# A change to a kernel

A Trainium2 kernel in raw Bass. Each change is traced through the code before it is run; then its result is given, and at the end why.

## The inputs

From the reference program:

~~~python
kernel_name = 'mk_seq_preln_d2_jaxref_r8_9a6016'
~~~

The reference program's inputs, by name, type and shape:

~~~text
L0_attn_x: float32 [16, 256, 128]
L0_attn_Wq: float32 [8, 8]
L0_attn_Wk: float32 [8, 8]
L0_attn_Wv: float32 [8, 8]
L0_attn_Wu: float32 [128, 128]
L0_attn_bu: float32 [128]
L0_ffn_gate_weight: float32 [8, 128]
L0_ffn_w1: float32 [8, 512, 128]
L0_ffn_b1: float32 [8, 512]
L0_ffn_w2: float32 [8, 128, 512]
L0_ffn_b2: float32 [8, 128]
L1_attn_Wq: float32 [128, 128]
L1_attn_Wk: float32 [128, 128]
L1_attn_Wv: float32 [128, 128]
L1_attn_Wproj: float32 [128, 128]
L1_attn_alpha_raw: float32 [16]
L1_attn_beta_raw: float32 [16]
L1_ffn_w_gate: float32 [352, 128]
L1_ffn_w_up: float32 [352, 128]
L1_ffn_w_down: float32 [128, 352]
~~~

## The kernel

This version passes the check below. Parts that the changes do not touch are left out, as marked.

~~~python
from contextlib import ExitStack
import numpy as np
import concourse.bass as bass
from concourse import mybir
F32 = mybir.dt.float32
F32R = mybir.dt.float32r
BF16 = mybir.dt.bfloat16
I32 = mybir.dt.int32
ALU = mybir.AluOpType
ACT = mybir.ActivationFunctionType
AX = mybir.AxisListType
P = 128
B, T, D = 16, 256, 128
TOK = B * T
NT = TOK // P
# ... lines 16 to 25 left out
INTER = 352
BLK = 16
LNCH = 4
LNT = NT // LNCH
# ... lines 30 to 54 left out
def known(n, *values):
    return isinstance(n, int) and n in values
class Tally:
    def __init__(self, engine, sem):
        self.engine, self.sem, self.n, self.loop, self.per = engine, sem, 0, None, 0
    def done(self, instruction):
        instruction.then_inc(self.sem, 1)
# ... lines 62 to 64 left out
    def wait(self):
        self.engine.wait_ge(self.sem, self.value())
    def step(self, instruction):
        self.done(instruction)
        self.wait()
    def enter(self, i, per):
        self.loop, self.per, self.start = i, per, self.n
# ... lines 72 to 74 left out
def build(nc, t, stages=9):
    ctx = ExitStack()
    with ctx:
# ... lines 78 to 82 left out
        x = sb("x", [P, NT, D])
        xnT = sb("xnT", [P, TOK])
        halves = sb("halves", [P, NT, 6])
        def col(k):
            return const[:, C_COL + k:C_COL + k + 1]
        def stage(name):
            s = ExitStack()
            return s, (lambda n, shape, dt=F32: s.enter_context(nc.sbuf_tensor(f"{name}_{n}", shape, dt))), \
                (lambda n: s.enter_context(nc.semaphore(f"{name}_{n}")))
        def measure(dve, tile, n):
# ... lines 93 to 99 stand in the diff
                mv = sbl("mv", [P, NT, 2])
                dev = sbl("dev", [P, NT])
# ... lines 102 to 108 stand in the diff
                    @block.sync
                    def _(sp):
                        sync(sp)
                    @block.vector
                    def _(dve):
                        v = Tally(dve, chain)
                        def moments(c):
                            if arrived is not None:
                                dve.wait_ge(arrived[c], 16)
                                for u in range(c * LNT, (c + 1) * LNT):
                                    v.done(dve.bn_stats(halves[:, u, :], x[:, u, :]))
                                v.wait()
                            for u in range(c * LNT, (c + 1) * LNT):
                                last = dve.bn_aggr(mv[:, u, :], halves[:, u, :])
                            last.then_inc(measured, 1)
                        def scales(c):
                            at = slice(c * LNT, (c + 1) * LNT)
                            dve.wait_ge(rooted, c + 1)
                            v.step(dve.reciprocal(inv[:, at], dev[:, at]))
                            dve.scalar_tensor_tensor(out=off[:, at], in0=mv[:, at, 0], scalar=-1.0, in1=inv[:, at],
                                                     op0=ALU.mult, op1=ALU.mult).then_inc(scaled, 1)
                            if c >= 2:
                                dve.wait_ge(turned, c - 1)
                            for k in range(NA, LNT):
                                u = c * LNT + k
                                last = dve.tensor_scalar(xn[:, c % 2, k, :], x[:, u, :], mv[:, u, 0:1],
                                                         inv[:, u:u + 1], ALU.subtract, ALU.mult)
                            last.then_inc(normed_b, 1)
                        def store(c):
                            dve.wait_ge(turned, c + 1)
                            at = (c * LNT + 4) * P
                            dve.tensor_copy(xnT[:, at:at + 512], bank[(2 * c + 1) % 4][:, :]).then_inc(stored_b, 1)
                        if arrived is not None:
                            vector(dve)
                        moments(0)
                        for c in range(LNCH):
                            if arrived is None and when[2] == c:
                                vector(dve)
                            if c + 1 < LNCH:
                                moments(c + 1)
                            scales(c)
# ... lines 150 to 157 stand in the diff
                    @block.scalar
                    def _(act):
                        def root(c):
                            at = slice(c * LNT, (c + 1) * LNT)
                            act.wait_ge(measured, c + 1)
                            act.activation(dev[:, at], mv[:, at, 1], ACT.Sqrt, bias=col(EPSC)).then_inc(rooted, 1)
                        def norm(c):
                            act.wait_ge(scaled, c + 1)
                            if c >= 2:
                                act.wait_ge(turned, c - 1)
                            for k in range(NA):
                                u = c * LNT + k
                                last = act.activation(xn[:, c % 2, k, :], x[:, u, :], ACT.Identity,
                                                      bias=off[:, u:u + 1], scale=inv[:, u:u + 1])
                            last.then_inc(normed_a, 1)
                        def store(c):
                            act.wait_ge(turned, c + 1)
                            at = c * LNT * P
                            act.activation(xnT[:, at:at + 512], bank[2 * c % 4][:, :], ACT.Identity).then_inc(stored_a, 1)
                        if when[1] == 0:
                            scalar(act)
                        root(0)
                        for c in range(LNCH):
                            if c > 0 and when[1] == c:
                                scalar(act)
                            if c + 1 < LNCH:
                                root(c + 1)
                            norm(c)
# ... lines 186 to 191 stand in the diff
                            if when[0] == c:
                                tensor(pe)
                            if quantize is None:
                                pe.wait_ge(normed_a, c + 1)
                                pe.wait_ge(normed_b, c + 1)
                            else:
                                pe.wait_ge(quantized, c + 1)
                            if c >= 2:
                                pe.wait_ge(stored_a, c - 1)
                                pe.wait_ge(stored_b, c - 1)
                            for k in range(LNT):
                                last = pe.transpose(bank[(2 * c + k // 4) % 4][:, (k % 4) * P:(k % 4 + 1) * P],
                                                    xn[:, c % 2, k, :], ident)
                            last.then_inc(turned, 1)
        def loads(engine, sem, pairs):
            for dst, src in pairs:
                engine.dma_start(dst, src).then_inc(sem, 16)
        def end():
            s, _, sem = stage("end")
            with s:
                written = sem("written")
                with nc.Block() as block:
                    @block.sync
                    def _(sp):
                        out = t["out"].rearrange("b (u p) d -> p (b u) d", p=P)
                        for c in range(LNCH):
                            sp.dma_start(out[:, c * LNT:(c + 1) * LNT, :],
                                         x[:, c * LNT:(c + 1) * LNT, :]).then_inc(written, 16)
                        sp.wait_ge(written, 16 * LNCH)
# ... lines 221 to 227 left out
        s, sba, sem = stage("att")
        with s:
# ... lines 230 to 240 left out
            s_in, s_pe, s_dve = sem("in"), sem("prep_pe"), sem("prep_dve")
            x_in = [sem(f"x_in{c}") for c in range(LNCH)]
            def sync(sp):
# ... lines 244 to 249 left out
                for c in range(LNCH):
                    sp.dma_start(x[:, c * LNT:(c + 1) * LNT, :], xt[:, c * LNT:(c + 1) * LNT, :]).then_inc(x_in[c], 16)
                for dst, src in ((b1n[:, :], t["L0_ffn_b1"].rearrange("e (c p) -> (e c) p", p=P)),
# ... lines 253 to 255 left out
                    sp.dma_start(dst, src).then_inc(w_in, 16)
# ... lines 257 to 302 left out
            (v_full, vt_ready, vt_full, va_ready, qk_full, part, qk_ready, s_full, max_done, m_ready, mt_full, qm_ready,
             st_full, p_ready, p_used, u_ready, ut_full, yn_ready, yt_full, ynT_ready, out_full, x_done, zero, chain,
             pchain, top_done) = (
                sem(n) for n in ("v_full vt_ready vt_full va_ready qk_full part qk_ready s_full max_done m_ready "
# ... lines 307 to 314 left out
            def after(engine, signal, count):
                if not isinstance(count, int) or count > 0:
                    engine.wait_ge(signal, count)
            with nc.Block() as block:
                @block.tensor
                def _(pe):
# ... lines 321 to 333 left out
                    def scores(b, par, g, r):
# ... lines 335 to 337 left out
                        rows = slice(32 * r, 32 * r + 24)
# ... lines 339 to 349 left out
                    def scores_t(b, par, g, r):
# ... lines 351 to 353 left out
                        rows = slice(32 * r, 32 * r + 26)
# ... lines 355 to 373 left out
                    def turn_outputs(b, u):
                        if u == 0:
                            pe.wait_ge(u_ready, b * 2 + 2)
# ... lines 377 to 392 left out
                    def phase(b, par, _=None):
                        first, final = isinstance(b, int) and b == 0, isinstance(b, int) and b > 0
                        for g in range(G):
                            n = b * G + g
                            for r in range(R):
# ... lines 398 to 401 left out
                                if r == 1 and not final:
                                    pe.wait_ge(qk_ready, n + 4)
                                    if g == 0 and not first:
                                        pe.wait_ge(x_done, b)
# ... lines 406 to 456 left out
                    pe.wait_ge(x_done, B)
# ... lines 458 to 461 left out
                def _(act):
# ... lines 463 to 471 left out
                    def split(n, g):
                        act.wait_ge(qk_full, n + 1)
                        after(act, qk_ready, n - 1)
                        act.activation(tmp[:, g % 2, 0, :], bank[1][:, 0:T], ACT.Identity, scale=col(QSGN))
                        act.activation(tmp[:, g % 2, 1, :], bank[1][:, T:2 * T], ACT.Identity, bias=col(KBIAS),
                                       scale=col(KSGN)).then_inc(part, 1)
                    def store_outputs(b, half):
# ... lines 479 to 481 left out
                        act.activation(usb[:, 2 * half:2 * half + 2, :].rearrange("p g t -> p (g t)"),
                                       bank[6 + half][:, :], ACT.Identity).then_inc(u_ready, 1)
                    def phase(b, par, _=None):
                        first, final = isinstance(b, int) and b == 0, isinstance(b, int) and b > 0
                        for g in range(G):
                            for r in range(R):
                                h = g * R + r
                                if r == 1 and not final:
                                    split(b * G + (g + 4), g)
                                act.wait_ge(st_full, b * H + h + 1)
                                after(act, p_used, b * H + h - 3)
                                s = bank[4 + r % 2]
                                act.activation(prob[:, r, :], s[:, 0:3 * P], ACT.Exp).then_inc(p_ready, 1)
                                if r == 0 and g == 0 and not final:
                                    store_v(b + 1)
                                elif r == 0 and g == 2 and not final:
                                    store_va(b + 1, 1 - par)
                                elif r == 2 and g == 0 and not first:
                                    store_outputs(b - 1, 1)
                                elif r == 2 and g == 2:
                                    store_outputs(b, 0)
# ... lines 503 to 510 left out
                def _(pool):
                    v = Tally(pool, pchain)
                    def columns(n, g):
                        heads = slice(g * R, (g + 1) * R)
                        pool.wait_ge(top_done, n + 1)
                        ones = const[:, C_ONES:C_ONES + 2 * R].rearrange("p (u r) -> p u r", u=2)
                        v.step(pool.tensor_tensor(mh[:, :, heads], mx[:, 1:3, heads], ones, ALU.mult))
                        m4 = mcols[:, :, g, :].rearrange("p u (r c) -> p u r c", r=R)
                        pool.tensor_tensor(m4[:, :, :, 25], mx[:, 1:3, heads], mh[:, :, heads].bitcast(F32),
                                           ALU.subtract)
                        pool.tensor_copy(m4[:, :, :, 24], mh[:, :, heads].bitcast(F32)).then_inc(m_ready, 1)
                    pool.memset(mcols[:, :, :, :], 0.0).then_inc(zero, 1)
                    pool.wait_ge(zero, 4)
                    with pool.Fori(0, B) as b:
                        v.enter(b, G)
                        for g in range(G):
                            columns(b * G + g, g)
                        v.leave(B)
                @block.vector
                def _(dve):
                    v = Tally(dve, chain)
                    def join(n, par, g):
# ... lines 533 to 536 left out
                        dve.scalar_tensor_tensor(out=ks[:, par, g, :], in0=bank[1][:, T:2 * T], scalar=col(KKEEP),
                                                 in1=tmp[:, g % 2, 1, :].bitcast(F32), op0=ALU.mult,
                                                 op1=ALU.add).then_inc(qk_ready, 1)
# ... lines 540 to 547 left out
                    def with_max(n, par, g):
                        dve.wait_ge(mt_full, n + 1)
                        after(dve, st_full, (n - 1) * R)
                        dve.tensor_tensor(qm[:, g % 2, :], bank[0][:, 0:T], qs[:, par, g, :].bitcast(F32),
                                          ALU.add).then_inc(qm_ready, 1)
                    def divide(b, u):
# ... lines 554 to 556 left out
                        dve.tensor_tensor(yn[:, u, :, :], ut[:, :, 0:DH],
                                          rden[:, u, :].unsqueeze(2).broadcast_to((P, H, DH)),
                                          ALU.mult).then_inc(yn_ready, 1)
# ... lines 560 to 562 left out
                    def add(b):
                        dve.wait_ge(out_full, b + 1)
                        xt = x[:, bass.ts(b, 2), :]
                        dve.tensor_tensor(xt, bank[1][:, 0:2 * D].rearrange("p (u d) -> p u d", u=2), xt,
                                          ALU.add).then_inc(x_done, 1)
                        dve.wait_ge(x_done, b + 2)
                        measure(dve, b * 2, 2)
                    def phase(b, par, loop=None):
# ... lines 571 to 595 left out
                    dve.memset(rden[:, :, :], 0.0).then_inc(x_done, 1)
                    dve.wait_ge(x_done, 1)
# ... lines 598 to 621 left out
        s, sbf, sem = stage("ffn")
        with s:
# ... lines 624 to 674 left out
            with sg:
# ... lines 676 to 690 left out
                l_full, xh_ready, counted, summed, g_ready, gt_full, gt_stored, chain = (
                    semg(n) for n in "l_full xh_ready counted summed g_ready gt_full gt_stored chain".split())
                with nc.Block() as block:
                    @block.tensor
                    def _(pe):
                        for k in range(NT):
                            last = pe.matmul(bank[0][:, k * E:(k + 1) * E], xnT[:, k * P:(k + 1) * P], gwT[:, :],
                                             start=True, stop=True)
                        last.then_inc(l_full, 1)
                        def total(n, width):
                            pe.wait_ge(counted, n)
                            pe.matmul(bank[1][:, 0:width], const[:, C_ONES:C_ONES + P], count[:, 0:width], start=True,
                                      stop=True).then_inc(summed, 1)
                        total(1, 1)
                        with pe.Fori(0, 15) as i:
                            total(i + 2, 3)
                        total(17, 1)
                        pe.wait_ge(g_ready, 1)
                        for k in range(NT // 4):
                            if k >= 4:
                                pe.wait_ge(gt_stored, k - 3)
                            for j in range(4):
                                last = pe.transpose(bank[2 + k % 4][0:2 * E, j * P:(j + 1) * P], parts[:, 4 * k + j, :],
                                                    ident)
                            last.then_inc(gt_full, 1)
                    @block.scalar
                    def _(act):
                        for c in range(LNCH):
                            part = slice(c * LNT * P, (c + 1) * LNT * P)
                            act.activation(xh[:, part], xnT[:, part], ACT.Identity).then_inc(xh_ready, 1)
                        for k in range(NT // 4):
                            act.wait_ge(gt_full, k + 1)
                            act.activation(gT[:, k * 512:(k + 1) * 512], bank[2 + k % 4][0:2 * E, :],
                                           ACT.Identity).then_inc(gt_stored, 1)
                    @block.vector
                    def _(dve):
# ... lines 727 to 774 left out
            NB = 512
            NI = TOK // NB
# ... lines 777 to 779 left out
            hid, gs, gated = (w1n[:, at:at + 4 * n, :].rearrange("p (n a) d -> p n (a d)", n=n)
                              for at, n in ((0, 4), (16, 2), (24, 2)))
            acc = w2n[:, 0, :]
            spare = sbf("spare", [P, 6])
            FREE_H, FREE_Y, FREE_G, FREE_A, FREE_X = 4, 2, 1, 1, 1
            h_full, hid_ready, hh_ready, hl_ready, h_used, g_full, gs_ready, y_full, y_used, acc_done, a_full, x_added, chain = (
# ... lines 786 to 790 left out
            def blocks(engine, phase, *rest):
                with engine.Fori(0, NI - 1) as tb:
                    phase(tb, False, *rest)
                phase(NI - 1, True, *rest)
            with nc.Block() as block:
                @block.tensor
                def _(pe):
# ... lines 798 to 819 left out
                    def phase(tb, final):
                        for k, (b, n) in enumerate(chunks(tb, final)):
                            hidden(b, n)
                            down(tb, k)
                        if final:
                            for n in range(NCH - LAG, NCH):
                                down(tb, n)
                        pe.wait_ge(acc_done, tb + 1)
                        pe.wait_ge(x_added, tb + 1)
                        for k in range(4):
                            last = pe.transpose(bank[7][:, k * P:(k + 1) * P], acc[:, k * P:(k + 1) * P], ident)
                        last.then_inc(a_full, 1)
# ... lines 832 to 835 left out
                def _(act):
# ... lines 837 to 850 left out
                    def phase(tb, final):
                        for b, n in chunks(tb, final):
                            gelu(b, n)
                            high(b, n)
# ... lines 855 to 859 left out
                def _(dve):
# ... lines 861 to 865 left out
                    def combine(tb, e):
# ... lines 867 to 871 left out
                        dve.scalar_tensor_tensor(out=to, in0=bank[4 + e % 2][:, :], scalar=b2T[:, e:e + 1],
                                                 in1=gs[:, e % 2, :], op0=ALU.add, op1=ALU.mult).then_inc(y_used, 1)
                        if e >= 1:
                            dve.wait_ge(y_used, tb * E + (e + 1 + FREE_Y))
                            add = dve.tensor_tensor(acc[:, :], acc[:, :], gated[:, e % 2, :], ALU.add)
                            if e == E - 1:
                                add.then_inc(acc_done, 1)
                            else:
                                v.step(add)
                    def add(tb):
                        dve.wait_ge(a_full, tb + (1 + FREE_A))
                        xt = x[:, bass.ts(tb, 4), :]
                        dve.tensor_tensor(xt, bank[7][:, :].rearrange("p (u d) -> p u d", u=4), xt,
                                          ALU.add).then_inc(x_added, 1)
                        dve.wait_ge(x_added, tb + (1 + FREE_X))
                        measure(dve, tb * 4, 4)
                    def phase(tb, final):
                        for k, (b, n) in enumerate(chunks(tb, final)):
                            if k == NCH - 1:
                                combine(tb, E - 1)
                                add(tb)
                            elif k % CH == CH - 1:
                                combine(tb, k // CH)
                            low(b, n)
                        if final:
                            combine(tb, E - 1)
                            add(tb)
                    dve.memset(acc[:, :], 0.0).then_inc(hid_ready, FREE_H)
                    for k, (signal, free) in enumerate(((hl_ready, FREE_H), (h_used, FREE_H), (gs_ready, FREE_G),
                                                        (y_used, FREE_Y), (a_full, FREE_A), (x_added, FREE_X))):
                        dve.memset(spare[:, k:k + 1], 0.0).then_inc(signal, free)
# ... lines 903 to 912 left out
        s, sbt, sem = stage("delta")
        with s:
            TB = 16
            SUB = 4
            NS = TB // SUB
            NB = 512
# ... lines 919 to 926 left out
            w_in, turned, stored, rates_full, sig, chain = (
                sem(n) for n in "w_in turned stored rates_full sig chain".split())
# ... lines 929 to 958 left out
            sp_, sbp, _ = stage("deltap")
            with sp_:
                ksq = sbp("ksq", [P, 2, NB])
                norm = sbp("norm", [P, 2, NB])
                inv = sbp("inv", [P, 2, NB])
# ... lines 964 to 966 left out
                (k_full, k_sq, n_full, rooted, v_full, v_ready, q_full, q_ready, k_ready, pk_ready, pq_ready, pp_full,
                 g_ready, h_ready, tri_ready, tri_used, zero, chain) = (
                    sem(n) for n in ("k_full k_sq n_full rooted v_full v_ready q_full q_ready k_ready pk_ready "
                                     "pq_ready pp_full g_ready h_ready tri_ready tri_used zero chain2").split())
                NC = TOK // NB
                def after(engine, signal, count):
                    if count > 0:
                        engine.wait_ge(signal, count)
                def steps_of(a, c):
                    return a[:, c * NB:(c + 1) * NB].rearrange("p (n t) -> p t n", t=SUB)
                with nc.Block() as block:
                    @block.tensor
                    def _(pe):
                        def products(c):
# ... lines 981 to 983 left out
                            rows = prod[:, c % 2].rearrange("p a k n -> p (a k n)")
# ... lines 985 to 1008 left out
                    def _(act):
                        def store_products(c):
# ... lines 1011 to 1021 left out
                            act.activation(hq[:, 2:NP, at], bank[7][:, :].rearrange("p (k n) -> p k n", k=4),
                                           ACT.Identity).then_inc(h_ready, 1)
# ... lines 1024 to 1028 left out
                        for c in range(NC):
# ... lines 1030 to 1038 left out
                            act.activation(qT[:, c * NB:(c + 1) * NB], bank[3][:, :], ACT.Identity).then_inc(q_ready, 1)
# ... lines 1040 to 1043 left out
                    def _(dve):
                        v = Tally(dve, chain)
                        def lower(c):
# ... lines 1047 to 1051 left out
                            dve.tensor_tensor(g[:, 2:5:2, :], g[:, 2:5:2, :], cc, ALU.add).then_inc(tri_ready, 1)
                        for c in range(NC):
# ... lines 1054 to 1056 left out
                            dve.tensor_tensor(kn[:, c * NB:(c + 1) * NB], bank[c % 2][:, :], inv[:, c % 2, :],
                                              ALU.mult).then_inc(k_ready, 1)
# ... lines 1059 to 1069 left out
                    def _(pool):
                        pool.memset(tri[:, :, :, :, :], 0.0).then_inc(zero, 1)
                        pool.wait_ge(zero, 1)
                        def spread(c):
                            pool.wait_ge(tri_ready, c + 1)
                            nb = NB // T
# ... lines 1076 to 1080 left out
                        for c in range(NC):
                            pool.wait_ge(k_ready, c + 1)
                            pool.wait_ge(q_ready, c + 1)
# ... lines 1084 to 1114 left out
            (r_full, k_in, q_in, b_in, blk_done, mq_ready, ys_full, ys_read, zero, chain, p_full, added) = (
                sem(n) for n in "r_full k_in q_in b_in blk_done mq_ready ys_full ys_read zero3 chain3 p_full added".split())
            def blocks(engine, phase):
                with engine.Fori(0, (NBLK - 2) // 2) as i:
                    for k in range(2):
                        phase(i * 2 + (k + 1), i * (2 * TB) + (k + 1) * TB, (k + 1) % 2)
            with nc.Block() as block:
                @block.tensor
                def _(pe):
                    def spread(n, t0):
                        for m in range(8):
# ... lines 1126 to 1129 left out
                            rows = (kview if m < 4 else qview)[:, :, bass.ds(t0, TB)]
                            for j in range(2):
                                last = pe.matmul(bank[m % 4][:, j * NBT:(j + 1) * NBT], sel[:, 2 * (m % 4) + j, :],
                                                 rows, start=True, stop=True)
                            last.then_inc(r_full, 1)
                    def sum_y(n):
                        pe.wait_ge(mq_ready, n + 1)
                        rows = mq[:, :, :, :].rearrange("p t b e -> p e (t b)")
# ... lines 1138 to 1164 left out
                def _(act):
# ... lines 1166 to 1199 left out
                def _(pool):
# ... lines 1201 to 1223 left out
                def _(dve):
                    v = Tally(dve, chain)
                    v.step(dve.memset(state[:, 0, 0, :, :], 0.0))
                    def steps(n, _, par):
# ... lines 1228 to 1231 left out
                        for k in range(NS):
                            ops = 9 if not (last and k == NS - 1) else 6
                            for op in range(ops):
                                for half in range(2):
# ... lines 1236 to 1241 left out
                                    if ready[half] is not None:
                                        dve.wait_ge(chain, ready[half])
# ... lines 1244 to 1268 left out
                                    else:
                                        if k == NS - 1 and half == 0 and not first:
                                            dve.wait_ge(mq_ready, n)
                                        ins = dve.tensor_tensor(nxt, now, delta[:, half], ALU.add)
# ... lines 1273 to 1278 left out
                    with dve.Fori(0, (NBLK - 2) // 2) as i:
                        v.enter(i, 2 * (NS * 9 * 2 - 1))
# ... lines 1281 to 1284 left out
                    for k in range(NT // 4):
                        dve.wait_ge(p_full, k + 1)
                        xt = x[:, 4 * k:4 * k + 4, :]
                        dve.tensor_tensor(xt, bank[5 + k % 2][:, :].rearrange("p (u d) -> p u d", u=4), xt,
                                          ALU.add).then_inc(added, 1)
                        dve.wait_ge(added, k + 1)
                        measure(dve, 4 * k, 4)
        if stages < 4:
            return end()
        s, sbq, sem = stage("fp4")
        with s:
            KC = [(0, P), (P, P), (2 * P, INTER - 2 * P)]
            wgn = sbq("wgn", [P, 2, 3, D])
            wdn = sbq("wdn", [P, INTER])
# ... lines 1299 to 1328 stand in the diff
                for k, n in enumerate(("gate", "up")):
                    w = t["L1_ffn_w_" + n]
                    pairs += [(wgn[0:m, k, j, :], w[at:at + m, :]) for j, (at, m) in enumerate(KC)]
                loads(sp, w_in, pairs + [(wdn[:, :], t["L1_ffn_w_down"])])
            def vector(dve):
                v = Tally(dve, chain)
# ... lines 1335 to 1343 stand in the diff
                dve.wait_ge(turned, 3)
                dve.tensor_copy(wdT[:, 0:2, :].rearrange("p a d -> p (a d)"), bank[6][:, 0:2 * D])
                dve.tensor_copy(wdT[0:KC[2][1], 2, :], bank[6][0:KC[2][1], 2 * D:3 * D]).then_inc(stored, 1)
            def tensor(pe):
                for k in range(2):
                    pe.wait_ge(w_q, k + 1)
                    for j, (at, m) in enumerate(KC):
                        last = pe.transpose(bank[4 + k][:, at:at + m], wgn[0:m, k, j, :], ident[0:m, 0:m])
                    last.then_inc(turned, 1)
                pe.wait_ge(w_q, 3)
# ... lines 1354 to 1360 stand in the diff
            silu = sbq("silu", [P, 4, INTER])
# ... lines 1362 to 1369 stand in the diff
                        phase(i * 2 + (k + 1), (k + 1) % 2)
            with nc.Block() as block:
                @block.tensor
                def _(pe):
                    def expand(n, par):
                        pe.wait_ge(x_ready, n + 1)
                        for k in range(4):
                            if not known(n, 0) or k >= 2:
                                pe.wait_ge(gu_ready, n * 4 + (k - 1))
                            for j in range(2):
                                last = pe.matmul(bank[2 * (k % 2) + j][:, 0:INTER], xs[:, par, k * P:(k + 1) * P],
                                                 wgT[:, j, :], start=True, stop=True)
                            last.then_inc(gu_full, 1)
                    def turn(n, par):
                        pe.wait_ge(q_ready, n + 1)
                        if not known(n, 0):
                            pe.wait_ge(hT_ready, n * 3)
                        for j, (at, m) in enumerate(KC):
                            for k in range(4):
                                last = pe.transpose(bank[4 + j][0:m, k * P:(k + 1) * P], hid[:, par, k, at:at + m],
                                                    ident)
                            last.then_inc(t_full, 1)
                    def contract(n):
                        pe.wait_ge(hT_ready, n * 3 + 3)
                        if not known(n, 0):
                            pe.wait_ge(x_done, n)
                        for k in range(4):
                            for j, (at, m) in enumerate(KC):
                                last = pe.matmul(bank[7][:, k * D:(k + 1) * D], hT[0:m, j, k * P:(k + 1) * P],
                                                 wdT[0:m, j, :], start=(j == 0), stop=(j == 2))
                        last.then_inc(d_full, 1)
                    def phase(n, par):
                        expand(n + 1, 1 - par)
                        turn(n, par)
                        contract(n)
                    expand(0, 0)
                    phase(0, 0)
                    blocks(pe, phase)
                    turn(NI - 1, 1)
                    contract(NI - 1)
                @block.scalar
                def _(act):
                    def gates(n):
                        for k in range(4):
                            act.wait_ge(gu_full, n * 4 + (k + 1))
                            if not known(n, 0):
                                act.wait_ge(h_ready, n * 4 + (k - 3))
                            act.activation(silu[:, k, :], bank[2 * (k % 2)][:, 0:INTER], ACT.Silu)
                            act.activation(up[:, k, :], bank[2 * (k % 2) + 1][:, 0:INTER],
                                           ACT.Identity).then_inc(gu_ready, 1)
                    def store(n):
                        if not known(n, 0):
                            act.wait_ge(d_full, n)
                        for j, (at, m) in enumerate(KC):
                            act.wait_ge(t_full, n * 3 + (j + 1))
                            act.activation(hT[0:m, j, :], bank[4 + j][0:m, :], ACT.Identity).then_inc(hT_ready, 1)
                    def phase(n, par):
                        gates(n + 1)
                        store(n)
                    gates(0)
                    phase(0, 0)
                    blocks(act, phase)
                    store(NI - 1)
                @block.gpsimd
                def _(pool):
                    def fetch(n, par):
                        if isinstance(n, int):
                            at = slice(n * NB, (n + 1) * NB)
                        else:
                            pool.wait_ge(gu_full, n * 4 - 4)
                            at = bass.ts(n, NB)
                        pool.tensor_copy(xs[:, par, :], xnT[:, at]).then_inc(x_ready, 1)
                    def gate(n, par):
# ... lines 1443 to 1462 stand in the diff
                        dve.tensor_tensor(xt, bank[7][:, :].rearrange("p (u d) -> p u d", u=4), xt,
# ... lines 1464 to 1476 stand in the diff
                @block.sync
                def _(sp):
                    out = t["out"].rearrange("b (u p) d -> p (b u) d", p=P)
                    with sp.Fori(0, NI) as i:
                        sp.wait_ge(x_done, i + 1)
                        sp.dma_start(out[:, bass.ts(i, 4), :], x[:, bass.ts(i, 4), :]).then_inc(written, 16)
                    sp.wait_ge(written, 16 * NI)
_INS = ["L0_attn_x", "L0_attn_Wq", "L0_attn_Wk", "L0_attn_Wv", "L0_attn_Wu", "L0_attn_bu", "L0_ffn_gate_weight",
        "L0_ffn_w1", "L0_ffn_b1", "L0_ffn_w2", "L0_ffn_b2", "L1_attn_Wq", "L1_attn_Wk", "L1_attn_Wv",
        "L1_attn_Wproj", "L1_attn_alpha_raw", "L1_attn_beta_raw", "L1_ffn_w_gate", "L1_ffn_w_up", "L1_ffn_w_down"]
def kernel(**inputs):
    import concourse.bacc as bacc
    from concourse.bass_utils import run_bass_kernel_spmd
    nc = bacc.Bacc("TRN2", target_bir_lowering=False, num_devices=1)
    arrays = {f"in_{n}": np.ascontiguousarray(inputs[n]) for n in _INS}
    arrays["in_const"] = constants()
    t = {n[3:]: nc.dram_tensor(n, a.shape, mybir.dt.from_np(a.dtype), kind="ExternalInput").ap()
         for n, a in arrays.items()}
    t["out"] = nc.dram_tensor("out_x", (B, T, D), F32, kind="ExternalOutput").ap()
# ... lines 1496 to 1498 left out
~~~

## The check

Each version is built for the chip and then run in the instruction-level simulator with its race detector on. The run must end, and the outputs must be finite and agree with the reference within bounds. A version can fail by a data race, a semaphore race, a deadlock, NaN or inf, wrong values, a read of memory that it has not written, or a refusal by the build. The simulator fills memory that was never written with NaN and refuses most reads of bytes that still belong to an earlier tile.

## Change 1, to the kernel above

~~~diff
--- before.py
+++ after.py
@@ -93,7 +93,7 @@
             for u in range(n):
                 at = bass.ds(tile + u, 1)
                 dve.bn_stats(halves[:, at, :].rearrange("p a s -> p (a s)"), x[:, at, :].rearrange("p a d -> p (a d)"))
-        def layernorm(name, sync, tensor, scalar, vector, when=(0, 0, 0), quantize=None, arrived=None):
+        def layernorm(name, sync, tensor, scalar, vector, when=(0, 0, 0), quantize=None, rescale=None, arrived=None):
             s, sbl, sem = stage(name)
             with s:
                 xn = sbl("xn", [P, 2, LNT, D])
@@ -102,7 +102,8 @@
                 inv = sbl("inv", [P, NT])
                 off = sbl("off", [P, NT])
                 measured, rooted, scaled = sem("measured"), sem("rooted"), sem("scaled")
-                normed_a, normed_b, quantized = sem("normed_a"), sem("normed_b"), sem("quantized")
+                normed_a, normed_b = sem("normed_a"), sem("normed_b")
+                units_ready, quantized = sem("units_ready"), sem("quantized")
                 turned, stored_a, stored_b, chain = sem("turned"), sem("stored_a"), sem("stored_b"), sem("chain")
                 NA = 4
                 with nc.Block() as block:
@@ -150,8 +151,9 @@
                             if quantize is not None:
                                 dve.wait_ge(normed_a, c + 1)
                                 dve.wait_ge(normed_b, c + 1)
-                                quantize(dve, v, xn[:, c % 2].rearrange("p k d -> p (k d)"), LNT * D).then_inc(quantized, 1)
-                                dve.wait_ge(quantized, c + 1)
+                                quantize(dve, v, xn[:, c % 2].rearrange("p k d -> p (k d)"), LNT * D,
+                                         c % 2).then_inc(units_ready, 1)
+                                dve.wait_ge(units_ready, c + 1)
                             if c >= 1:
                                 store(c - 1)
                         store(LNCH - 1)
@@ -186,6 +188,12 @@
                             if c >= 1:
                                 store(c - 1)
                         store(LNCH - 1)
+                    @block.gpsimd
+                    def _(pool):
+                        for c in range(LNCH if rescale is not None else 0):
+                            pool.wait_ge(units_ready, c + 1)
+                            rescale(pool, xn[:, c % 2].rearrange("p k d -> p (k d)"), LNT * D,
+                                    c % 2).then_inc(quantized, 1)
                     @block.tensor
                     def _(pe):
                         for c in range(LNCH):
@@ -1299,30 +1307,34 @@
             wgT = sbq("wgT", [P, 2, INTER])
             wdT = sbq("wdT", [P, 3, D])
             QMAX = 4 * INTER
-            qmax = sbq("qmax", [P, QMAX // BLK])
+            qmax = sbq("qmax", [P, 2, QMAX // BLK])
             qinv = sbq("qinv", [P, QMAX // BLK])
-            qx = sbq("qx", [P, QMAX])
+            qx = sbq("qx", [P, 2, QMAX])
             qp = sbq("qp", [P, QMAX])
             qt = sbq("qt", [P, QMAX])
-            def quantize(dve, v, data, n):
+            def rescale(engine, data, n, par):
+                blocks = data.rearrange("p (k c) -> p k c", c=BLK)
+                return engine.tensor_tensor(blocks, qx[:, par, 0:n].rearrange("p (k c) -> p k c", c=BLK),
+                                            qmax[:, par, 0:n // BLK].unsqueeze(2).broadcast_to((P, n // BLK, BLK)),
+                                            ALU.mult)
+            def quantize(dve, v, data, n, par):
                 nb = n // BLK
                 blocks = data.rearrange("p (k c) -> p k c", c=BLK)
-                top, inv = qmax[:, 0:nb], qinv[:, 0:nb]
+                top, inv, qu = qmax[:, par, 0:nb], qinv[:, 0:nb], qx[:, par, 0:n]
                 wide = lambda a: a.unsqueeze(2).broadcast_to((P, nb, BLK))
-                q3 = qx[:, 0:n].rearrange("p (k c) -> p k c", c=BLK)
+                q3 = qu.rearrange("p (k c) -> p k c", c=BLK)
                 v.step(dve.tensor_reduce(top, blocks, AX.X, ALU.max, apply_absolute_value=True))
                 v.step(dve.tensor_scalar(top, top, 1.0 / 6.0, 1e-12, ALU.mult, ALU.max))
                 v.step(dve.reciprocal(inv, top))
                 v.step(dve.scalar_tensor_tensor(out=q3, in0=blocks, scalar=1.0 - 2.0 ** -22, in1=wide(inv),
                                                 op0=ALU.mult, op1=ALU.mult))
-                v.step(dve.tensor_scalar(qt[:, 0:n].bitcast(I32), qx[:, 0:n].bitcast(I32), 0x7F800000, None,
+                v.step(dve.tensor_scalar(qt[:, 0:n].bitcast(I32), qu.bitcast(I32), 0x7F800000, None,
                                          ALU.bitwise_and))
                 v.step(dve.tensor_scalar(qp[:, 0:n], qt[:, 0:n], 1.0, None, ALU.max))
                 v.step(dve.scalar_tensor_tensor(out=qt[:, 0:n], in0=qp[:, 0:n], scalar=1.5 * 2.0 ** 22,
-                                                in1=qx[:, 0:n], op0=ALU.mult, op1=ALU.add))
-                v.step(dve.scalar_tensor_tensor(out=qx[:, 0:n], in0=qp[:, 0:n], scalar=-1.5 * 2.0 ** 22,
-                                                in1=qt[:, 0:n], op0=ALU.mult, op1=ALU.add))
-                return dve.tensor_tensor(blocks, q3, wide(top), ALU.mult)
+                                                in1=qu, op0=ALU.mult, op1=ALU.add))
+                return dve.scalar_tensor_tensor(out=qu, in0=qp[:, 0:n], scalar=-1.5 * 2.0 ** 22,
+                                                in1=qt[:, 0:n], op0=ALU.mult, op1=ALU.add)
             w_in, w_q, turned, stored, chain = (sem(n) for n in "w_in w_q turned stored chain".split())
             def sync(sp):
                 pairs = []
@@ -1335,9 +1347,13 @@
                 v.step(dve.memset(wgn[96:P, :, 2, :], 0.0))
                 dve.wait_ge(w_in, 16 * 7)
                 for k in range(2):
-                    quantize(dve, v, wgn[:, k, :, :].rearrange("p j d -> p (j d)"), 3 * D).then_inc(w_q, 1)
+                    rows = wgn[:, k, :, :].rearrange("p j d -> p (j d)")
+                    v.step(quantize(dve, v, rows, 3 * D, 0))
+                    rescale(dve, rows, 3 * D, 0).then_inc(w_q, 1)
                     dve.wait_ge(w_q, k + 1)
-                quantize(dve, v, wdn[:, :], INTER).then_inc(w_q, 1)
+                v.step(quantize(dve, v, wdn[:, :], INTER, 0))
+                rescale(dve, wdn[:, :], INTER, 0).then_inc(w_q, 1)
+                dve.wait_ge(w_q, 3)
                 for k in range(2):
                     dve.wait_ge(turned, k + 1)
                     dve.tensor_copy(wgT[:, k, :], bank[4 + k][:, 0:INTER]).then_inc(stored, 1)
@@ -1354,7 +1370,7 @@
                 for j, (at, m) in enumerate(KC):
                     last = pe.transpose(bank[6][0:m, j * D:(j + 1) * D], wdn[:, at:at + m], ident)
                 last.then_inc(turned, 1)
-            layernorm("ln4", sync, tensor, lambda act: None, vector, (1, 0, 1), quantize)
+            layernorm("ln4", sync, tensor, lambda act: None, vector, (1, 0, 1), quantize, rescale)
             NB = 512
             NI = TOK // NB
             xs = sbq("xs", [P, 2, NB])
@@ -1362,8 +1378,8 @@
             up = sbq("up", [P, 4, INTER])
             hid = sbq("hid", [P, 2, 4, INTER])
             hT = sbq("hT", [P, 3, NB])
-            (x_ready, gu_full, gu_ready, h_ready, q_ready, t_full, hT_ready, d_full, x_done, written, chain) = (
-                sem(n) for n in "x_ready gu_full gu_ready h_ready q_ready t_full hT_ready d_full x_done written chain2".split())
+            (x_ready, gu_full, gu_ready, h_ready, u_ready, q_ready, t_full, hT_ready, d_full, x_done, written, chain) = (
+                sem(n) for n in "x_ready gu_full gu_ready h_ready u_ready q_ready t_full hT_ready d_full x_done written chain2".split())
             def blocks(engine, phase):
                 with engine.Fori(0, (NI - 2) // 2) as i:
                     for k in range(2):
@@ -1443,20 +1459,28 @@
                         for k in range(4):
                             pool.wait_ge(gu_ready, n * 4 + (k + 1))
                             pool.tensor_tensor(hid[:, par, k, :], silu[:, k, :], up[:, k, :], ALU.mult).then_inc(h_ready, 1)
+                    def scaled(n, par):
+                        pool.wait_ge(u_ready, n + 1)
+                        rescale(pool, hid[:, par, :, :].rearrange("p k n -> p (k n)"), 4 * INTER,
+                                par).then_inc(q_ready, 1)
                     def phase(n, par):
                         gate(n, par)
                         fetch(n + 1, 1 - par)
+                        scaled(n - 1, 1 - par)
                     fetch(0, 0)
                     fetch(1, 1)
                     gate(0, 0)
                     blocks(pool, phase)
                     gate(NI - 1, 1)
+                    scaled(NI - 2, 0)
+                    scaled(NI - 1, 1)
                 @block.vector
                 def _(dve):
                     v = Tally(dve, chain)
                     def quantized(n, par):
                         dve.wait_ge(h_ready, n * 4 + 4)
-                        quantize(dve, v, hid[:, par, :, :].rearrange("p k n -> p (k n)"), 4 * INTER).then_inc(q_ready, 1)
+                        quantize(dve, v, hid[:, par, :, :].rearrange("p k n -> p (k n)"), 4 * INTER,
+                                 par).then_inc(u_ready, 1)
                     def add(n):
                         dve.wait_ge(d_full, n + 1)
                         xt = x[:, 4 * n:4 * n + 4, :] if isinstance(n, int) else x[:, bass.ts(n, 4), :]
@@ -1464,13 +1488,13 @@
                                           ALU.add).then_inc(x_done, 1)
                     quantized(0, 0)
                     with dve.Fori(0, (NI - 2) // 2) as i:
-                        v.enter(i, 2 * 8)
+                        v.enter(i, 2 * 7)
                         for k in range(2):
-                            dve.wait_ge(q_ready, i * 2 + (k + 1))
+                            dve.wait_ge(u_ready, i * 2 + (k + 1))
                             quantized(i * 2 + (k + 1), (k + 1) % 2)
                             add(i * 2 + k)
                         v.leave((NI - 2) // 2)
-                    dve.wait_ge(q_ready, NI - 1)
+                    dve.wait_ge(u_ready, NI - 1)
                     quantized(NI - 1, 1)
                     add(NI - 2)
                     add(NI - 1)
~~~

### Trace

1. Hunks in order.
- `layernorm` signature: new `rescale=None` before `arrived`.
- Semaphores: `units_ready` is new beside `quantized`.
- DVE chunk loop: `quantize` gets parity `c % 2`, increments `units_ready`, and waits on it.
- New `@block.gpsimd` in `layernorm`: it waits on `units_ready`, rescales `xn[:, c % 2]`, and increments `quantized`.
- `qmax` becomes [P, 2, 88] and `qx` becomes [P, 2, 1408]. `qinv`, `qp`, `qt` stay single.
- `quantize` ends with the units in `qx[:, par]`; new `rescale` multiplies by `qmax[:, par]`.
- `vector(dve)`: the three weight quantizations use parity 0, rescale on DVE, and gain `dve.wait_ge(w_q, 3)`.
- The `layernorm("ln4", ...)` call passes `rescale`.
- Main FFN block: new `u_ready`; Pool gains `scaled`; DVE waits on `u_ready`; `v.enter(i, 2 * 7)`.

2. Tally count. `quantize` now holds the steps reduce, scale/max, reciprocal, stt, and, max, stt, which is 7. The eighth operation is returned unstepped and carries `u_ready`. Two calls per trip give 14, and `v.enter(i, 2 * 7)` says 14. The count agrees.

3. Operands. `rescale` on Pool reads `qx` and `qmax` and writes `xn` or `hid`, all in SBUF, so the rule that GpSimd cannot reach PSUM is not touched. Chunk length is LNT*D = 8*128 = 1024, within 1408; `4 * INTER` = 1408 fits exactly. The extra space is 5,632 + 352 = 5,984 bytes per partition. The visible fp4 tensors with `x` and `xnT` come to roughly 100 KiB, far below the limit, although some allocations are left out.

4. Signature. Could another caller pass `arrived` by position? Those call lines are left out, so nothing is concluded from them. For callers without `rescale`, `range(... else 0)` makes the Pool body empty.

5. FFN loop, NI = 8. Pool runs `fetch(0)`, `fetch(1)`, `gate(0)`, then for n = 1..6 `gate(n)`, `fetch(n+1)`, `scaled(n-1)`, then `gate(7)`, `scaled(6)`, `scaled(7)`. DVE runs `quantized(0)`, then `quantized(n)`, `add(n-1)`.
First trip, n = 1: `gate(1)` needs `gu_ready` 5..8. ACT `gates(1)` provides them before `store(0)`, and its `h_ready` waits 1..4 come from `gate(0)`. PE `expand(1)` precedes `turn(0)` and needs `x_ready` 2, given by the early `fetch(1, 1)`. `fetch(2)` waits for `gu_full` 4, which `expand(0)` supplies. `scaled(0)` waits for `u_ready` 1 from `quantized(0)`. Then `q_ready` 1 frees `turn(0)`, so the first trip moves.

6. Middle trip, n = 3. PE `turn(2)` needs `q_ready` 3, from `scaled(2)` behind `gate(3)` and `fetch(4)`. `gate(3)` needs `gu_ready` 13..16 from `gates(3)`, which follows `store(1)`, which needs `turn(1)` and `q_ready` 2, from Pool's previous trip. `fetch(4)` needs `gu_full` 12, from `expand(2)`, already issued in PE phase 1. No cycle. Last: `scaled(7, 1)` needs `u_ready` 8 from `quantized(7)`, which needs `h_ready` 32 from `gate(7)`; `add(7)` follows `contract(7)`. The loop drains.

7. Can `quantized(n)` overwrite `qx[:, n % 2]` while `scaled(n-2)` reads it? Before `quantized(n)`, DVE executed `add(n-2)` with `dve.wait_ge(d_full, n + 1)` for that n-2. `contract(n-2)` follows `hT_ready`, which follows `t_full`, and `turn` waits `q_ready`. Thus `scaled(n-2)` has completed. For n = 2, `add(0)` ran in trip n = 1; `quantized(0)` and `quantized(1)` are the first users of their slots in this block. `qp`, `qt`, `qinv` are touched by DVE alone, with `dve.wait_ge(u_ready, ...)` between calls.

8. Can `gate(n)` overwrite `hid[par]` under `turn(n-2)`? ACT issues `gates(n)` after `store(n-2)`, which waited for all three `t_full` increments of n-2. `pool.wait_ge(gu_ready, n * 4 + (k + 1))` inherits that.

9. LayerNorm chunks among themselves. `quantize(c)` for c >= 2 reuses parity c-2. `scales(c)` first has `dve.wait_ge(turned, c - 1)`, and PE transposes chunk c-2 only after `pe.wait_ge(quantized, c + 1)` for that chunk, meaning its rescale is complete. Ordered.

10. The weight preparation uses parity 0 as well. Where does it sit? The call has `when` = (1, 0, 1) and no `arrived`, so `if arrived is None and when[2] == c: vector(dve)` fires at c = 1, first thing in that trip.
DVE order by hand:
- c = 0: `moments(1)`, `scales(0)`, `quantize(..., 0)` into `qx[:, 0, 0:1024]` and `qmax[:, 0, 0:64]`; `units_ready` becomes 1; `dve.wait_ge(units_ready, 1)`; `store` is skipped since c >= 1 fails.
- c = 1: `vector(dve)`: memset of `wgn[96:P, :, 2, :]`, `dve.wait_ge(w_in, 16 * 7)`, then `quantize(dve, v, rows, 3 * D, 0)`.
Pool at the same time: `units_ready` 1 releases `rescale` of chunk 0, reading `qx[:, 0, 0:1024]` and `qmax[:, 0, 0:64]`.

11. Does anything order Pool's chunk-0 rescale before the weight `quantize`? The candidates are `v.step` on the DVE's own chain, the `w_in` wait fed by weight DMAs, and `units_ready`, which DVE itself raises. None waits for `quantized` 1 or layernorm's `turned` 1. The first DVE wait on the latter is `store(0)`, after `quantize` of chunk 1, later than `vector`.
The DVE reduce writes `qmax[:, 0, 0:24]`, the next step rewrites it, and the fourth writes `qx[:, 0, 0:384]`, all bytes Pool is reading. The Trainium skill states that engines are independent and unsynchronized access to the same memory is a hazard.

12. Is overlap realistic? Both sides start from the same `units_ready` increment. The skill gives about 2.6 cycles per element for a two-input GpSimd operation, so 1024 elements take about 2.2 µs at 1.2 GHz. DVE has only a 256-element memset and a 384-element reduce before its first write, if the weights have arrived. The shared-port lock may shift the times but carries no ordering.

13. Within `vector` itself: the step after each `quantize`, then `w_q` waits 1, 2, 3, close its own reuse, and `quantize` of chunk 1 uses parity 1. `tensor(pe)` needs `w_q` and runs after chunk 0's transposes, so no deadlock arises there.

14. Weighing. The FFN pipeline and chunk-to-chunk reuse are closed by waits. The parity-0 `qmax`/`qx` conflict between Pool's chunk-0 rescale and DVE's weight quantization is unordered on every schedule. It would also corrupt scales and units in chunk 0, but a race detector should report the conflict before values are compared. The forecast is a data race in ln4.

Verdict before the run: it fails with a data race (chance of passing: 4 in 100).

### Result

The version failed with a data race.

~~~text
RaceCondition: Single-core race (core 0)
WRITE(fp4_qmax) without proper synchronization with prior op READ(fp4_qmax) which is Pool instruction #376, but this WRITE is only synchronized with Pool instructions through #375.
Prior Instruction I-7160 :  PL TensorTensor wait:S[ln4_units_ready]>=1 out=[dt.float32@ln4_xn_set:[[2048, 128], [1, 1024]]] in=[dt.float32@fp4_qx_set:[[2816, 128], [1, 1024]], dt.float32@fp4_qmax_set:[[176, 128], [1, 64], [0, 16]]] op=AluOpType.mult  update:S[ln4_quantized]++1
Current Instruction I-6952 : DVE TensorReduce wait:S[fp4_w_in]>=112 out=[dt.float32@fp4_qmax_set:[[176, 128], [1, 24]]] in=[dt.float32@fp4_wgn_set:[[768, 128], [16, 24], [1, 16]]] op=AluOpType.max axis=AxisListType.X apply_absolute_value=True  update:S[fp4_chain]++1
~~~

## Trying a fix

Steps 10 and 11 found it: Pool #376, I-7160, reads 64 columns of `fp4_qmax` after `units_ready` 1, while DVE I-6952, held only by `w_in` 112, writes 24 of them. Parity 1 is idle here, so the weights can use it without another wait.

~~~diff
--- before.py
+++ after.py
@@ -1349,9 +1349,9 @@
                 for k in range(2):
                     rows = wgn[:, k, :, :].rearrange("p j d -> p (j d)")
-                    v.step(quantize(dve, v, rows, 3 * D, 0))
-                    rescale(dve, rows, 3 * D, 0).then_inc(w_q, 1)
+                    v.step(quantize(dve, v, rows, 3 * D, 1))
+                    rescale(dve, rows, 3 * D, 1).then_inc(w_q, 1)
                     dve.wait_ge(w_q, k + 1)
-                v.step(quantize(dve, v, wdn[:, :], INTER, 0))
-                rescale(dve, wdn[:, :], INTER, 0).then_inc(w_q, 1)
+                v.step(quantize(dve, v, wdn[:, :], INTER, 1))
+                rescale(dve, wdn[:, :], INTER, 1).then_inc(w_q, 1)
                 dve.wait_ge(w_q, 3)
                 for k in range(2):
~~~

The weights now write parity 1 of `qmax` and `qx`, which Pool first reads for chunk 1 after `units_ready` 2. The `w_q` wait for 3 closes the weight reads before chunk 1 reuses that half. Scratch `qp`, `qt` and `qinv` stays on DVE. No wait, count or space changes. The remaining risk is a second fault in the FFN loop that the early race hid; its reuse passes through `q_ready`, `t_full` and `d_full`, so passing is likely. Chance of passing: 91 in 100.

The patched version passed the check.

The run confirms that parity 1 removes the reported conflict and that no fault it hid shows; the patched version was not run on a chip. It cures the fault and gives up nothing: Pool's rescale of chunk 0 may still overlap the weight work. The choice rests on `when` = (1, 0, 1): started at c = 2, the weights on parity 1 would meet Pool's chunk 1 in the same way. No other printed place needs mending.

## Why change 1 failed

The deciding rule, from the Trainium skill: engines run in parallel and are ordered only by semaphores, so unsynchronized access to one memory is a hazard. Before the change, DVE did the final multiply itself and waited on its own `quantized`, so the shared scratch had one user engine. A chip can be harmed when the DVE writes land before Pool's reads; not run, and a late weight DMA may hide it.

The trace in hindsight. The forecast was right, and steps 10 and 11 decided it. Step 14 overstates with "would also corrupt scales and units in chunk 0": lack of order is certain, but corruption needs DVE's write before Pool's read, as step 12's "if the weights have arrived" allows. Step 4 rested on left-out calls and said so. Step 12 errs in putting the 384-element reduce before the DVE's "first write": the reduce is itself the first write to the shared bytes, as step 11 says. The first result settles that the race is reported; whether values would differ stays open. The patched version passed with the FFN pipeline as the change wrote it, which agrees with steps 5 to 9.

To carry over. When the last step of a helper moves to another engine and leaves its scratch to be read there, check that every later write to the same slot, from any caller of the helper, is ordered after the new engine's reads, by a wait on its completion or by a chain of waits that leads back to it.
